# A change to a kernel

A Trainium2 kernel in raw Bass. Each change is traced through the code before it is run; then its result is given, and at the end why.

## The inputs

The reference program's inputs, by name, type and shape:

~~~text
x: float32 [6250, 256]
src: int32 [100000]
dst: int32 [100000]
edge_attr_64: float32 [100000, 64]
L0_gnn_Wq: float32 [256, 256]
L0_gnn_bq: float32 [256]
L0_gnn_Wk: float32 [256, 256]
L0_gnn_bk: float32 [256]
L0_gnn_Wv: float32 [256, 256]
L0_gnn_bv: float32 [256]
L0_gnn_We: float32 [256, 64]
L0_gnn_Wskip: float32 [256, 256]
L0_gnn_bskip: float32 [256]
L0_mix_Wq: float32 [256, 256]
L0_mix_bq: float32 [256]
L0_mix_Wk: float32 [256, 256]
L0_mix_bk: float32 [256]
L0_mix_Wv: float32 [256, 256]
L0_mix_bv: float32 [256]
L0_mix_Wo: float32 [256, 256]
L0_mix_bo: float32 [256]
L0_mix_W1: float32 [256, 1024]
L0_mix_b1: float32 [1024]
L0_mix_W2: float32 [1024, 256]
L0_mix_b2: float32 [256]
L0_mix_ln1_g: float32 [256]
L0_mix_ln1_b: float32 [256]
L0_mix_ln2_g: float32 [256]
L0_mix_ln2_b: float32 [256]
L0_ffn_Wr: float32 [256, 8]
L0_ffn_br: float32 [8]
L0_ffn_W1: float32 [8, 256, 256]
L0_ffn_b1: float32 [8, 256]
L0_ffn_g1: float32 [8, 256]
L0_ffn_be1: float32 [8, 256]
L0_ffn_m1: float32 [8, 256]
L0_ffn_v1: float32 [8, 256]
L0_ffn_W2: float32 [8, 256, 256]
L0_ffn_b2: float32 [8, 256]
L0_ffn_g2: float32 [8, 256]
L0_ffn_be2: float32 [8, 256]
L0_ffn_m2: float32 [8, 256]
L0_ffn_v2: float32 [8, 256]
L0_ffn_Wo: float32 [8, 256, 256]
L0_ffn_bo: float32 [8, 256]
~~~

## The kernel

This version passes the check below. Parts that the changes do not touch are left out, as marked.

~~~python
from contextlib import ExitStack
import numpy as np
import concourse.bass as bass
from concourse import mybir
F32 = mybir.dt.float32
I32 = mybir.dt.int32
F32R = mybir.dt.float32r
ALU = mybir.AluOpType
ACT = mybir.ActivationFunctionType
AX = mybir.AxisListType.X
N, E_, D, ED = 6250, 100000, 256, 64
H, C = 8, 32
T = 125
NT, ET = N // T, E_ // T
BN = 2 * T
NB = N // BN
# ... lines 17 to 19 left out
EP, E2 = ET // 2, 2 * T
SB = 18
STEPS = NB * SB
# ... lines 23 to 43 stand in the diff
R_GNN, R_MKV, R_BO, R_B2, R_G1, R_E1, R_G2, R_E2, R_BR = 0, 1024, 1536, 1792, 2048, 2304, 2560, 2816, 3072
ROWS = 3080
C_BQ, C_B1, C_G1, C_E1, C_FF = 0, 2, 10, 12, 14
COLS = C_FF + 10 * 16
def wait(eng, sem, value):
    if isinstance(value, int) and value <= 0:
        return
    eng.wait_ge(sem, value)
class Order:
    def __init__(self, eng, sem):
        self.eng, self.sem, self.n = eng, sem, 0
# ... lines 55 to 61 left out
def build(nc, a, out):
    ctx = ExitStack()
    with ctx:
        def sb(name, shape, dt=F32):
            return ctx.enter_context(nc.sbuf_tensor(name, shape, dt))
        def sem(name):
# ... lines 68 to 74 stand in the diff
        fence_d = dram("fence_d", (4, 128))
        region_x = sb("region_x", [128, NT * PV])
        early = ExitStack()
# ... lines 78 to 90 stand in the diff
        rows = region_r[0:T, ET * (RW + 2):ET * (RW + 2) + ROWS]
        cols = sb("cols", [128, COLS])
        bns = sb("bns", [128, 2, 2, 16])
        ident = sb("ident", [128, 128])
        blockm = sb("blockm", [128, 128])
# ... lines 96 to 101 stand in the diff
        walk_i = sb("walk_i", [SI, 3, SU], I32)
        walk_s = sb("walk_s", [SI, 6, SU])
        kvbd = sb("kvbd", [128, 2, KV])
        wr = sb("wr", [128, 2, NX])
# ... lines 106 to 112 stand in the diff
        wcat = weights[:, 0:2048].rearrange("p (c n) -> p c n", c=2)
        wmkv = weights[:, 2048:3072].rearrange("p (c n) -> p c n", c=2)
        wcat_p, wmkv_p = ([wx_low[:, at + 3072 * i:at + 3072 * i + size].rearrange("p (c n) -> p c n", c=2) for i in (1, 2)]
# ... lines 116 to 118 left out
        wmq = weights[:, 3072:3584].rearrange("p (c n) -> p c n", c=2)
# ... lines 120 to 123 left out
        assert 3 * 4096 <= ET * (RW + 2) + R_BR
        wxh, wxl = ([w[:, 4096 * i:4096 * (i + 1)].rearrange("p (e c n) -> p e c n", e=NX, c=2) for i in range(3)]
                    for w in (wx_up, wx_low))
        used = [0]
        def carve(start, *shape, parts=128):
            size = int(np.prod(shape))
            if start is not None:
# ... lines 131 to 137 stand in the diff
            names = "abcd"[:len(shape)]
            return flat.rearrange(f"p ({' '.join(names)}) -> p {' '.join(names)}",
# ... lines 140 to 147 stand in the diff
        xnb = carve(None, 2, D, parts=T)
        skp = carve(None, 2, D, parts=T)
        kt = carve(None, 2, D, parts=T)
        krelu = carve(None, 2, D, parts=T)
        kexp = carve(None, 2, D, parts=T)
        kphi = carve(None, 2, D, parts=T)
        vone = carve(None, 2, 2, 129, parts=T)
        zero = carve(None, 129)
        assert used[0] <= 8200
        mxt = carve(0, 2, 2, BN)
        mres = carve(None, 2, D, parts=T)
        mq, mqe, mqp = (carve(None, 2, BN) for _ in range(3))
        mat = carve(None, 2, BN)
        mx1 = carve(None, 2, D, parts=T)
# ... lines 162 to 169 stand in the diff
        mden = rec_tail[:, 6 * D:6 * D + 4 * H].rearrange("p (o t h) -> p o t h", o=2, t=2)
        assert used[0] <= 8200
        wf, wl = region_s[0:SI, 8200:8200 + EP], region_s[0:SI, 8600:8600 + EP]
        wz, wi = region_s[0:SI, 9000:9000 + EP].bitcast(I32), region_s[0:SI, 9400:9400 + EP].bitcast(I32)
        walk_k = sb("walk_k", [SI, 2 * SU], I32)
        dstb = carve(8200, RA, E2, parts=T).bitcast(I32)
        jb_all = carve(None, STEPS, parts=T)
        jneg = carve(None, STEPS, parts=T)
# ... lines 178 to 186 stand in the diff
        assert (RA + RP) * E2 + 2 * D <= 3072
        hott = tail[0:T, 3072:3072 + RA * E2].rearrange("p (r n) -> p r n", r=RA)
        scores = rec[:, :, :].rearrange("p e m -> p (e m)")[:, 0:ET * H]
        sc_a = region_x[:, 0:CE]
        sc_m = region_x[:, CE:2 * CE + 1]
        sc_f = region_s[:, 0:CE]
        CUT = 3072
# ... lines 194 to 202 stand in the diff
        fx2 = carve(None, 2, 2, D, parts=T)
        fxh, fxl = (parts_x[:, i] for i in range(2))
        fh = carve(None, 2, 2, BN)
        fh1h, fh1l, fh2h, fh2l = (parts_h[:, i] for i in range(4))
        fw = carve(None, 2, 2, NX, parts=T)
        fwt = carve(None, 2, BN, parts=NX)
        fyb = carve(None, 2, 2, D, parts=T)
        psum = ctx.enter_context(nc.psum_tensor("psum", [128, 8, 512], F32))
# ... lines 211 to 214 left out
        a_stored = [sem(f"a_stored{u}") for u in range(2)]
# ... lines 216 to 226 left out
        gather_go = sem("gather_go")
        gathered = [sem(f"gathered{r}") for r in range(RK)]
        att_in = [sem(f"att_in{r}") for r in range(RA)]
# ... lines 230 to 237 stand in the diff
        ends_ready, carry_ready, shifted, exped, back, back_out = (
            sem("ends_ready"), sem("carry_ready"), sem("shifted"), sem("exped"), sem("back"), sem("back_out"))
# ... lines 240 to 250 stand in the diff
            sem("f_wt"), sem("f_wtc"), sem("f_h1"), sem("f_r1"), sem("f_h2"), sem("f_r2"), sem("f_y"), sem("f_ya"))
        f_bo, f_bo_done, f_outr = sem("f_bo"), sem("f_bo_done"), sem("f_outr")
        f_wh, f_wl, f_xh, f_r1h, f_r2h = sem("f_wh"), sem("f_wl"), sem("f_xh"), sem("f_r1h"), sem("f_r2h")
        f_stored = [sem(f"f_stored{u}") for u in range(2)]
        CONST_A, CONST_B = 16 * 6, 16 * 9
        block = ctx.enter_context(nc.Block())
        def node_rows(t_expr, k=1):
            return bass.ds(t_expr * T, k * T)
        def tile_pair(ref, place):
            return ref[:, bass.ds(place, 2, CH), :]
# ... lines 261 to 264 left out
        def store_mix(eng, b):
            eng.wait_ge(m_outr, b + 1)
            eng.dma_start(res_d[bass.ds(b * BN, BN), :].rearrange("(t p) d -> p t d", p=T), mout[:, :, :]).then_inc(m_stored, 16)
        def twice(eng, n, body, order=()):
# ... lines 269 to 282 left out
        def _(sp):
# ... lines 284 to 289 left out
            sp.dma_start(rows[:, :], a["rows"]).then_inc(c_a, 16)
# ... lines 291 to 297 left out
            sp.dma_start(walk[0:1, 0, LAGW:LAGW + STEPS], walk_d[0:1, :]).then_inc(walk_in, 16)
            sp.dma_start(walk[0:1, 1, LAGQ:LAGQ + STEPS], walk_d[1:2, :]).then_inc(walk_in, 16)
            sp.dma_start(walk[0:1, 2, LAGP:LAGP + STEPS], walk_d[2:3, :]).then_inc(walk_in, 16)
            with nc.allow_non_contiguous_dma(reason="one row to every partition"):
                sp.dma_start(jb_all, jb_d.rearrange("i s -> (i s)").partition_broadcast(T)).then_inc(walk_in, 16)
            def store_a(t, u):
                sp.wait_ge(xnt_ready, t + 1)
                sp.wait_ge(xnb_ready, t + 1)
# ... lines 306 to 313 stand in the diff
            sp.dma_start(wmq, a["w_mq"].rearrange("(c p) n -> p c n", p=128)).then_inc(c_b, 16)
            sp.dma_start(wmo, a["w_mo"].rearrange("(c p) n -> p c n", p=128)).then_inc(c_b, 16)
            sp.dma_start(wm1, a["w_m1"].rearrange("(c p) n -> p c n", p=128)).then_inc(c_b, 16)
            sp.dma_start(wm2, a["w_m2"].rearrange("(c p) n -> p c n", p=128)).then_inc(c_b, 16)
            for half in range(2):
                sp.dma_start(we[half * ED:(half + 1) * ED, :], a["w_e"]).then_inc(c_b, 16)
            sp.dma_start(iota[:, :], a["iota"]).then_inc(c_b, 16)
# ... lines 321 to 327 stand in the diff
                sp.dma_start(mxt[:, u], xnt_d[:, :, bass.ds(b * BN, BN)].rearrange("c p n -> p c n")).then_inc(m_in[u], 16)
            def load_xn(b, u):
                wait(sp, m_x1, b - 1)
                sp.dma_start(mxn[:, u], xn_d[bass.ds(b * BN, BN), :].rearrange("(t p) d -> p t d", p=T)).then_inc(m_xn_in[u], 16)
            def load_skip(b):
                wait(sp, m_outr, b)
                sp.dma_start(mres[:, :, :], skip_d[bass.ds(b * BN, BN), :].rearrange("(t p) d -> p t d", p=T)).then_inc(m_res_in, 16)
            dst_all = a["dst"]
            sp.wait_ge(walk_in, 64)
            regs = [sp.alloc_register(f"sp_pair{s}") for s in range(SU)]
            late = [sp.alloc_register(f"sp_late{s}") for s in range(SU)]
            def load_dst(k, ra, reg):
# ... lines 340 to 345 stand in the diff
                    k, ra = b * SB + s, s % RA
# ... lines 347 to 352 stand in the diff
                        sp.dma_start(att_b[half * ED:(half + 1) * ED, ra, :], a["attr_t"][:, bass.ds(i * E2, E2)]).then_inc(att_in[ra], 16)
                    if s >= LAGW or not (isinstance(b, int) and b == 0):
                        load_dst(k - LAGW, (s - LAGW) % RA, late[s % SU])
                    if s == 5:
                        load_xn(b, u)
                    if s == 10 and not (isinstance(b, int) and b < 2):
                        load_skip(b - 2)
            with nc.allow_non_contiguous_dma(reason="one row to every partition"):
                twice(sp, NB, b_body)
# ... lines 362 to 367 stand in the diff
            with nc.allow_non_contiguous_dma(reason="replicates dst over the heads"):
                for c in range(CH):
                    for piece, cut in zip(sc_d, (slice(0, CUT), slice(CUT - 1, CE))):
                        sp.dma_start(piece[c * H:(c + 1) * H, :],
                                     dst_flat[c:c + 1, cut].broadcast_to((H, cut.stop - cut.start))).then_inc(dst_in, 16)
                store_mix(sp, NB - 2)
                load_skip(NB - 1)
                store_mix(sp, NB - 1)
                sp.wait_ge(mask_ready, 1)
                sp.wait_ge(m_stored, 16 * NB)
# ... lines 378 to 380 left out
                sp.dma_start(fence[:, 0:4, :], fence_d.rearrange("k (c h) -> h k c", h=H)).then_inc(fence_in, 16)
                sp.wait_ge(carry_ready, 1)
                sp.dma_start(fence_d[0:2, :].rearrange("k (c h) -> h k c", h=H), fence[:, 8:10, :]).then_inc(fence_out, 16)
                sp.wait_ge(fence_out, 32)
                sp.dma_start(ends[:, 4:6], fence_d[0:2, :].rearrange("k p -> p k")).then_inc(fence_in, 16)
# ... lines 386 to 399 stand in the diff
            sp.wait_ge(acc_done, STEPS)
            def load_res(b, u):
                if not (isinstance(b, int) and b < 2):
                    sp.wait_ge(f_xn, b - 1)
                sp.dma_start(fres[:, u], res_d[bass.ds(b * BN, BN), :].rearrange("(t p) d -> p t d", p=T)).then_inc(f_in[u], 16)
            def store_out(b, u):
                sp.wait_ge(f_outr, b + 1)
                sp.dma_start(out[bass.ds(b * BN, BN), :].rearrange("(t p) d -> p t d", p=T), fyb[:, u]).then_inc(f_stored[u], 16)
# ... lines 408 to 420 left out
            sp.wait_ge(f_stored[0], 16 * ((NB + 1) // 2))
            sp.wait_ge(f_stored[1], 16 * (NB // 2))
        @block.gpsimd
        def _(pool):
            pool.dma_start(wz[:, :], a["dst_last"].broadcast_to((SI, EP))).then_inc(last_in, 16)
            nc.gpsimd.iota(wi[:, :], [[T, EP]], base=0, channel_multiplier=0).then_inc(walk_steps, 1)
            nc.gpsimd.iota(walk_k[:, 0:SU], [[T, SU]], base=0, channel_multiplier=T * SU).then_inc(walk_steps, 1)
            nc.gpsimd.iota(walk_k[:, SU:2 * SU], [[1, SU]], base=0, channel_multiplier=SU).then_inc(walk_steps, 1)
            nc.gpsimd.iota(node_i[:, :], [[0, 1]], base=0, channel_multiplier=1).then_inc(walk_steps, 1)
            pool.dma_start(src_t[:, :], a["src_t"]).then_inc(c_walk, 16)
            pool.dma_start(dst_t[:, :], a["dst_t"]).then_inc(c_walk, 16)
            pool.wait_ge(skip_row_ready, 1)
# ... lines 433 to 471 stand in the diff
            pe.wait_ge(c_a, CONST_A)
            pe.wait_ge(zero_ready, 1)
            for c in range(2):
                mm(psum[:, 6 + c, 0:129], zero[:, 0:128], zero[:, :], start=True, stop=False)
            def mm3(to, lhs, rhs, start, stop):
                mm(to, lhs[0], rhs[0], start=start, stop=False)
                mm(to, lhs[0], rhs[1], start=False, stop=False)
# ... lines 479 to 518 left out
            a_body(NT - 2, 0)
            a_body(NT - 1, 1, last_tile=True)
            state(NT - 1, 1)
            for c in range(2):
                last = mm(psum[:, 6 + c, 0:129], zero[:, 0:128], zero[:, :], start=False, stop=True)
            last.then_inc(state_done, 1)
            pe.wait_ge(c_b, CONST_B)
# ... lines 526 to 545 stand in the diff
                wait(pe, mult_done, k - 1)
                for w in range(2):
                    last = mm(psum[0:T, 2 + s % 2, w * D:(w + 1) * D], hott[:, s % RA, w * T:(w + 1) * T],
                              q_all[:, bass.ds(j, 1), :].rearrange("p o d -> p (o d)"), start=True, stop=True)
                last.then_inc(q_done, 1)
            def mix(b, u, g):
                kind = g[0]
                if kind == "q":
                    o = g[1]
                    if o == 0:
                        pe.wait_ge(m_in[u], (b // 2 + 1) * 16 if isinstance(b, int) else (b - u) * 8 + 16)
# ... lines 557 to 615 left out
            regs = [pe.alloc_register(f"pe_tile{s}") for s in range(SU)]
# ... lines 617 to 620 left out
            def b_body(b, u):
                for s in range(SB):
# ... lines 623 to 630 stand in the diff
                    if s in mix_at:
                        mix(b, u, mix_at[s])
# ... lines 633 to 638 stand in the diff
            pe.wait_ge(score_done, STEPS)
            for bt in range(CT):
                wait(pe, turned_out, bt - 3)
                tr(psum[:, bt % 4, 0:T], scores[:, bt * 128:(bt + 1) * 128], ident[0:T, 0:T]).then_inc(turned, 1)
            pe.wait_ge(exped, 1)
            for bt in range(CT):
                wait(pe, back_out, bt - 3)
# ... lines 646 to 654 stand in the diff
                for w in range(2):
                    last = mm(bank, hot[:, s % RA, w, :], pv[:, s, w, 0:PV], start=(w == 0), stop=(w == 1))
# ... lines 657 to 671 stand in the diff
                pe.wait_ge(f_xn, b + 1)
                wait(pe, f_tc, b)
                for t in range(2):
                    for c in range(2):
                        last = tr(psum[:, 6, c * BN + t * T:c * BN + (t + 1) * T], fxn[:, t, c * 128:(c + 1) * 128], ident[0:T, 0:T])
# ... lines 677 to 753 left out
            layer3(NB - 1, NX - 2)
            layer3(NB - 1, NX - 1)
        @block.scalar
        def _(act):
            copy, fn = nc.scalar.copy, nc.scalar.activation
            order = Order(act, act_o)
            def a_body(t, u):
# ... lines 761 to 767 stand in the diff
                    phi_k(t - 1, 1 - u)
            def phi_k(t, u):
# ... lines 770 to 774 left out
            for half in range(2):
                cut = slice(half * 512, (half + 1) * 512)
                copy(wcat_p[0][:, :, cut], wcat[:, :, cut]).then_inc(wa_up, 1)
            copy(wmkv_p[0], wmkv).then_inc(wa_up, 1)
# ... lines 779 to 786 left out
            copy(we_h[:, :], we[:, :]).then_inc(we_parts, 1)
            regs = [act.alloc_register(f"act_pair{s}") for s in range(SU)]
            def upper_att(k, s, turn_of):
                act.wait_ge(att_in[s % RA], turn_of * 32)
                wait(act, e_done, k - RP + 1)
                copy(att_parts[:, s % RP, :], att_b[:, s % RA, :]).then_inc(att_up, 1)
# ... lines 793 to 801 stand in the diff
                order(fn(hott[:, s % RA, :], dstb[:, s % RA, :], ACT.Abs, bias=jneg[:, bass.ds(k, 1)]))
                fn(hott[:, s % RA, :], hott[:, s % RA, :], ACT.Relu, bias=1.0, scale=-1.0).then_inc(hott_ready, 1)
            def mix(b, g):
                if g == "phi":
                    act.wait_ge(m_q, b + 1)
                    for c in range(2):
                        fn(mq[:, c, :], psum[:, 7, c * BN:(c + 1) * BN], ACT.Relu, bias=cols[:, C_BQ + c:C_BQ + c + 1])
                        last = fn(mqe[:, c, :], psum[:, 7, c * BN:(c + 1) * BN], ACT.Exp, bias=cols[:, C_BQ + c:C_BQ + c + 1])
                    last.then_inc(m_exp, 1)
                elif g == "turn":
                    act.wait_ge(m_att, b + 1)
                    copy(mat[:, :, :].rearrange("p c n -> p (c n)"), psum[:, 4, 0:2 * BN]).then_inc(m_at, 1)
# ... lines 814 to 828 left out
            def b_body(b, u):
                for s in range(SB):
                    k = b * SB + s
# ... lines 832 to 839 stand in the diff
                        mix(b, mix_at[s])
                    if s in late_at and not (isinstance(b, int) and b == 0):
# ... lines 842 to 849 stand in the diff
            for g in late_at.values():
                mix(NB - 1, g)
            order.reset()
            act.wait_ge(score_done, STEPS)
            for bt in range(CT):
                act.wait_ge(turned, bt + 1)
                copy(sc_a[:, bt * T:(bt + 1) * T], psum[:, bt % 4, 0:T]).then_inc(turned_out, 1)
            act.wait_ge(shifted, 1)
            fn(sc_a, sc_a, ACT.Exp, scale=SCALE).then_inc(exped, 1)
            sview = rec[:, :, :].rearrange("p (b c) m -> p b c m", c=CH)
            for bt in range(CT):
# ... lines 861 to 876 stand in the diff
            act.wait_ge(acc_done, STEPS)
            def turned_x(b, u):
                act.wait_ge(f_t, b + 1)
                if not (isinstance(b, int) and b < 2):
                    act.wait_ge(f_lg, b)
                    act.wait_ge(f_h1, (b - 1) * NX)
                copy(fxh[:, u].rearrange("p c n -> p (c n)"), psum[:, 6, 0:2 * BN]).then_inc(f_xh, 1)
            def upper_weights(e):
                for i in range(3):
                    copy(wxh[i][:, e].rearrange("p c n -> p (c n)"), wx[i][:, e].rearrange("p c n -> p (c n)")).then_inc(f_wh, 1)
            def relu(done, used, low, ready, bk, to, layer, b, e):
# ... lines 888 to 895 left out
                wait(act, used, n - 1)
                copy(to[:, e % 2].rearrange("p c n -> p (c n)"), fh[:, layer].rearrange("p c n -> p (c n)")).then_inc(ready, 1)
            def e_body(b, u, last_block=False):
                for e in range(NX):
# ... lines 900 to 907 left out
                    if e == 1:
                        act.wait_ge(f_wt, b + 1)
                        copy(fwt[:, u, :], psum[0:NX, 7, 256:256 + BN]).then_inc(f_wtc, 1)
# ... lines 911 to 913 left out
            copy(wr_h[:, :, :], wr[:, :, :]).then_inc(f_wh, 1)
# ... lines 915 to 928 left out
        def _(dve):
            tt, ts, stt = nc.vector.tensor_tensor, nc.vector.tensor_scalar, nc.vector.scalar_tensor_tensor
# ... lines 931 to 986 left out
            nc.vector.memset(walk.rearrange("p w n -> p (w n)"), 0).then_inc(walk_clear, 1)
            order.reset()
            def ln(t, u):
# ... lines 990 to 992 left out
                ts(xn[:, u, :], x_all[:, one, :].rearrange("p o d -> p (o d)"), st[:, 0:1], st[:, 2:3],
                   ALU.subtract, ALU.mult).then_inc(xn_ready, 1)
# ... lines 995 to 997 left out
            def phi_k(t, u):
                dve.wait_ge(kexp_ready, t + 1)
                wait(dve, state_done, t - 1)
                stt(kphi[:, u, :], kexp[:, u, :], 1.0, krelu[:, u, :], ALU.min, ALU.add).then_inc(kphi_ready, 1)
            def tables(t, u, last_tile):
# ... lines 1003 to 1009 stand in the diff
                dve.wait_ge(kv_done, t + 1)
                tt(kv[:, u, :], psum[0:T, 3, :], rows[:, R_GNN + 2 * D:R_GNN + 4 * D], ALU.add).then_inc(gnn_out, 1)
# ... lines 1012 to 1015 left out
                tt(kt[:, u, :], psum[0:T, 4 + u, 0:D], rows[:, R_MKV:R_MKV + D], ALU.add).then_inc(kt_ready, 1)
# ... lines 1017 to 1034 left out
            tt(skip_row, skip_row, rows[:, R_E2:R_E2 + D], ALU.add).then_inc(skip_row_ready, 1)
            order(tt(rows[:, R_B2:R_B2 + D], rows[:, R_B2:R_B2 + D], rows[:, R_E1:R_E1 + D], ALU.add))
            ln(0, 0)
            for half in range(2):
                dve.wait_ge(wa_up, half + 1)
                cut = slice(half * 512, (half + 1) * 512)
                tt(wcat_p[1][:, :, cut], wcat[:, :, cut], wcat_p[0][:, :, cut].bitcast(F32), ALU.subtract).then_inc(wa_low, 1)
# ... lines 1042 to 1055 left out
            dve.wait_ge(state_done, NT + 1)
# ... lines 1057 to 1063 left out
            ts(jneg, jb_all, -1.0, node[:, 0:1], ALU.mult, ALU.subtract).then_inc(jneg_ready, 1)
            order(nc.vector.memset(scores, 0.0))
            order.reset()
            regs = [dve.alloc_register(f"dve_walk{s}") for s in range(SU)]
            score_rows = scores.rearrange("p (e h) -> p e h", h=H)
            dve.wait_ge(we_parts, 1)
            tt(we_l[:, :], we[:, :], we_h[:, :].bitcast(F32), ALU.subtract).then_inc(we_parts, 1)
            def lower_att(k, s):
# ... lines 1072 to 1086 stand in the diff
                dve.wait_ge(red_done, k + 1)
                wait(dve, score_done, k)
                tt(to, to, part[:, s % 3, :].rearrange("p (w h) -> p w h", w=2), ALU.add).then_inc(score_done, 1)
            def mix(b, u, g):
                if g == "phi":
                    dve.wait_ge(m_exp, b + 1)
                    stt(mqp, mqe, 1.0, mq, ALU.min, ALU.add).then_inc(m_phi, 1)
# ... lines 1094 to 1106 left out
                elif g == "sum1":
                    dve.wait_ge(m_o, b + 1)
                    dve.wait_ge(m_xn_in[u], (b // 2 + 1) * 16 if isinstance(b, int) else (b - u) * 8 + 16)
# ... lines 1110 to 1133 left out
                elif g == "add2":
                    dve.wait_ge(m_res_in, (b + 1) * 16)
                    tt(mout[:, :, :], mx2[:, :, :], mres[:, :, :], ALU.add).then_inc(m_outr, 1)
# ... lines 1137 to 1139 left out
            def b_body(b, u):
                for s in range(SB):
                    k = b * SB + s
                    if s % SU == 0:
                        dve.load(regs, walk[0:1, 2, bass.ds(k, SU)])
                    if not (isinstance(b, int) and b == NB - 1 and s + AHEAD_LOW >= SB):
                        lower_att(k + AHEAD_LOW, s + AHEAD_LOW)
                    if s in last_at and not (isinstance(b, int) and b < 2):
                        mix(b - 2, u, last_at[s])
                    if s in late_at and not (isinstance(b, int) and b == 0):
# ... lines 1150 to 1156 stand in the diff
                        keep(k - LAGP, (s - LAGP) % SB, regs[s % SU])
            for s in range(AHEAD_LOW):
                lower_att(s, s)
            twice(dve, NB, b_body, (order,))
            total(STEPS - 1, SB - 1)
            dve.load(regs, walk[0:1, 2, STEPS:STEPS + SU])
# ... lines 1163 to 1177 left out
            dve.wait_ge(dst_in, 16 * 2 * CH)
# ... lines 1179 to 1187 left out
            order(ts(sc_m[:, 1:CE], sc_m[:, 1:CE], BIG, -BIG, ALU.mult, ALU.add))
            for g in [*late_at.values(), *last_at.values()]:
                mix(NB - 1, (NB - 1) % 2, g)
            order.reset()
            dve.wait_ge(turned_out, CT)
            dve.wait_ge(c_walk, 32)
# ... lines 1194 to 1201 stand in the diff
            order(scan(sc_f, m_fwd, sc_a, -BIG, ALU.add, ALU.max))
            order(nc.vector.tensor_copy(ends[:, 0:1], sc_f[:, CE - 1:CE]))
            order(scan(sc_f[:, ::-1], m_bwd, sc_a[:, ::-1], -BIG, ALU.add, ALU.max))
            nc.vector.tensor_copy(ends[:, 1:2], sc_f[:, 0:1]).then_inc(ends_ready, 1)
            dve.wait_ge(fence_in, 16)
            nc.vector.memset(fence[:, 4, 0:1], 0.0)
# ... lines 1208 to 1217 left out
            tt(fence[:, 9, 0:CH - 1], fence[:, 7, 1:CH], fence[:, 4, 1:CH], ALU.add).then_inc(carry_ready, 1)
# ... lines 1219 to 1222 left out
            dve.wait_ge(back, CT)
            order(nc.vector.memset(acc[:, 0:NT // 2, :], 0.0))
            order.reset()
            dve.wait_ge(acc_zero, 1)
            def add(k, s, reg):
                j = dve.snap(reg, min_val=0, max_val=NT - 1)
                dve.wait_ge(sum_done, k + 1)
                wait(dve, acc_done, k)
                to = acc[:, bass.ds(j, 1), :].rearrange("p o f -> p (o f)")
                tt(to, to, psum[0:T, 4 + s % 2, 0:PV], ALU.add).then_inc(acc_done, 1)
            def d_body(it):
                dve.load(regs, walk[0:1, 1, bass.ds(it * SU + LAGQ - LAG, SU)])
                for s in range(SU):
# ... lines 1236 to 1243 stand in the diff
                    if s >= LAG or not (isinstance(it, int) and it == 0):
                        add(k - LAG, s, regs[s])
            d_body(0)
            with dve.Fori(1, SI) as it:
                d_body(it)
            dve.load(regs, walk[0:1, 1, STEPS + LAGQ - LAG:STEPS + LAGQ - LAG + SU])
            for s in range(LAG):
                add(STEPS - LAG + s, s, regs[s])
            dve.wait_ge(acc_done, STEPS)
            def residual(b, u):
                dve.wait_ge(f_in[u], (b // 2 + 1) * 16 if isinstance(b, int) else (b - u) * 8 + 16)
# ... lines 1255 to 1277 left out
            def lower(upper_ready, ready, used, up, low, layer, b, e):
                n = b * NX + e
                dve.wait_ge(upper_ready, n + 1)
                wait(dve, used, n - 1)
# ... lines 1282 to 1285 left out
            def router(b, u):
# ... lines 1287 to 1291 left out
                tt(lg, lg, mx.broadcast_to((T, 2, NX)), ALU.subtract).then_inc(f_sm, 1)
# ... lines 1293 to 1339 left out
            def stored(b):
                dve.wait_ge(f_ya, b * NX + NX)
                dve.sem_inc(f_outr, 1)
# ... lines 1343 to 1383 left out
        "src_t": by_tile(src),
# ... lines 1385 to 1409 left out
~~~

## The check

Each version is built for the chip and then run in the instruction-level simulator with its race detector on. The run must end, and the outputs must be finite and agree with the reference within bounds. A version can fail by a data race, a semaphore race, a deadlock, NaN or inf, wrong values, a read of memory that it has not written, or a refusal by the build. The simulator fills memory that was never written with NaN and refuses most reads of bytes that still belong to an earlier tile.

## Change 1, to the kernel above

~~~diff
--- before.py
+++ after.py
@@ -23,21 +23,21 @@
 SU = 6
 SI = STEPS // SU
 assert STEPS >= EP + NT - 1 and SB % SU == 0
-RK, R, RA, RP = 9, 6, 3, 6
+RK, R, RA, RP = 6, 6, 3, 6
 CH = 16
 CE = E_ // CH
 CT = ET // CH
 RW = H + 2
 PV = D + H
 LAGD = 3
-LAGW = LAGD + 3
+LAGW = 3
 LAGQ = 5
 LAGP = 2
-AHEAD_UP = 4
-AHEAD_LOW = LAGQ + 3
+AHEAD_LOW = 3
+LAGV = 6
 LAG = 2
 KV = 128 + H // 2
-LAGS = 4
+CUT_P = 112
 WALK = STEPS + LAGQ + SU
 BIG = 1.0e30
 SCALE = float(C) ** -0.5
@@ -68,7 +68,7 @@
             return ctx.enter_context(nc.semaphore(name))
         def dram(name, shape, dt=F32):
             return nc.dram_tensor(name, shape, dt).ap()
-        k_tab, v_tab = dram("k_tab", (N, D)), dram("v_tab", (N, D))
+        kv_tab, ve_d = dram("kv_tab", (N, 2 * D)), dram("ve_d", (STEPS, T, 2, D))
         xn_d, xnt_d = dram("xn_d", (N, D)), dram("xnt_d", (2, 128, N))
         skip_d, res_d = dram("skip_d", (N, D)), dram("res_d", (N, D))
         walk_d, jb_d = dram("walk_d", (3, STEPS), I32), dram("jb_d", (SI, SU))
@@ -78,13 +78,13 @@
         with early:
             weights = early.enter_context(nc.sbuf_tensor("weights", [128, 12288], F32))
             region_r = early.enter_context(nc.sbuf_tensor("region_r", [128, ET * (RW + 2) + ROWS], F32))
-            region_s = early.enter_context(nc.sbuf_tensor("region_s", [128, 11400], F32))
+            region_s = early.enter_context(nc.sbuf_tensor("region_s", [128, 11240], F32))
         wx_low = sb("wx_low", [128, 12288], F32R)
         wx_up = sb("wx_up", [128, 12288], F32R)
         sb("rows_tail", [128, ET * (RW + 2) + ROWS - 12288])
         parts_x = sb("parts_x", [128, 2, 2, 2, BN], F32R)
         parts_h = sb("parts_h", [128, 4, 2, 2, BN], F32R)
-        sb("region_s_tail", [128, 11400 - 12 * 2 * BN])
+        sb("region_s_tail", [128, 11240 - 12 * 2 * BN])
         rec = region_r[0:T, 0:ET * RW].rearrange("p (e m) -> p e m", m=RW)
         src_t = region_r[0:T, ET * RW:ET * (RW + 1)].bitcast(I32)
         dst_t = region_r[0:T, ET * (RW + 1):ET * (RW + 2)].bitcast(I32)
@@ -96,6 +96,7 @@
         iota = sb("iota", [T, T])
         we = sb("we", [2 * ED, D])
         idx = sb("idx", [T, RK, 2], I32)
+        kv_more = sb("kv_more", [T, 2, 2, 2 * D])
         part = sb("part", [T, 3, 2 * H])
         node = sb("node", [T, 1])
         node_i = sb("node_i", [T, 1], I32)
@@ -106,7 +107,7 @@
         wr_h, wr_l = sb("wr_h", [128, 2, NX], F32R), sb("wr_l", [128, 2, NX], F32R)
         bo_e = sb("bo_e", [NX, D])
         ends = sb("ends", [128, 8])
-        fence = sb("fence", [H, 10, CH])
+        fence = weights[0:H, 12014:12014 + 10 * CH].rearrange("p (k c) -> p k c", k=10)
         stats = sb("stats", [T, 2, 16])
         ksum = sb("ksum", [128, 2])
         fsm = sb("fsm", [T, 2, 32])
@@ -131,7 +132,7 @@
                 used[0] = start
             at = used[0]
             used[0] += size
-            assert used[0] <= 11400, used
+            assert used[0] <= 11240, used
             flat = region_s[0:parts, at:at + size]
             if len(shape) == 1:
                 return flat
@@ -140,8 +141,8 @@
                                   **{n: s for n, s in zip(names[:-1], shape[:-1])})
         skip_row = rows[:, R_GNN:R_GNN + D]
         x_all = region_x[0:T, 0:NT * D].rearrange("p (t d) -> p t d", t=NT)
-        xstat = sb("xstat", [T, NT, 4])
-        xsix = sb("xsix", [T, 10, 6])
+        xstat = weights[0:T, 12014:12014 + 4 * NT].rearrange("p (t k) -> p t k", t=NT)
+        xsix = weights[0:T, 12014 + 4 * NT:12014 + 4 * NT + 60].rearrange("p (t k) -> p t k", t=10)
         xn = carve(0, 2, D, parts=T)
         xnt = carve(None, 2, 2, T)
         kv = carve(None, 2, 2 * D, parts=T)
@@ -162,8 +163,8 @@
         mx1t = carve(None, 2, BN)
         mh = carve(None, 8, BN)
         my = carve(None, 2, 2, D, parts=T)
-        mout = sb("mout", [T, 2, D])
-        mx2 = sb("mx2", [T, 2, D])
+        mout = rows[:, R_MKV:R_BO].rearrange("p (t d) -> p t d", t=2)
+        mx2 = carve(None, 2, D, parts=T)
         rec_tail = rec[:, :, :].rearrange("p e m -> p (e m)")[:, ET * H:ET * RW]
         mxn = rec_tail[:, 0:4 * D].rearrange("p (u t d) -> p u t d", u=2, t=2)
         matn = rec_tail[:, 4 * D:6 * D].rearrange("p (t d) -> p t d", t=2)
@@ -178,9 +179,9 @@
         walk = carve(None, 3, WALK, parts=1).bitcast(I32)
         q_all = x_all
         tail = weights[:, 8192:12288]
-        kg_a = tail[0:T, 0:6 * 2 * D].rearrange("p (r w d) -> p r w d", r=6, w=2)
-        kg_b = rows[:, 0:3 * 2 * D].rearrange("p (r w d) -> p r w d", r=3, w=2)
-        kg = [kg_a[:, r] for r in range(6)] + [kg_b[:, r] for r in range(3)]
+        kg_a = tail[0:T, 0:3 * 4 * D].rearrange("p (r w d) -> p r w d", r=3, w=2)
+        kg_b = rows[:, 0:4 * D].rearrange("p (w d) -> p w d", w=2)
+        kg = [kg_a[:, r] for r in range(3)] + [kg_b] + [kv_more[:, r] for r in range(2)]
         att_b = weights[:, 0:RA * E2].rearrange("p (r t) -> p r t", r=RA)
         att_parts = wx_low[:, RA * E2:(RA + RP) * E2].rearrange("p (r t) -> p r t", r=RP)
         we_h, we_l = (wx_low[:, (RA + RP) * E2 + i * D:(RA + RP) * E2 + (i + 1) * D] for i in range(2))
@@ -194,9 +195,8 @@
         sc_d = [weights[:, 0:CUT].bitcast(I32), weights[:, 8192:8192 + CE - CUT + 1].bitcast(I32)]
         acc = region_x[0:T, :].rearrange("p (t f) -> p t f", t=NT)
         vg = carve(0, R, 2, D, parts=T)
-        pv = carve(None, R, 2, D + RW, parts=T)
+        pv = carve(None, R, 2, D + H + 1, parts=T)
         hot = carve(None, RA, 2, T, parts=T)
-        att_d = carve(None, RA, E2)
         assert used[0] <= 8200
         fres = carve(12 * 2 * BN, 2, 2, D, parts=T)
         fgn = fxn = carve(None, 2, D, parts=T)
@@ -230,8 +230,8 @@
         dstb_in = [sem(f"dstb_in{r}") for r in range(RA)]
         jneg_ready, we_parts = sem("jneg_ready"), sem("we_parts")
         att_up, att_low = sem("att_up"), sem("att_low")
-        e_done, e_copied, hott_ready, q_done, mult_done, red_done, score_done = (
-            sem("e_done"), sem("e_copied"), sem("hott_ready"), sem("q_done"), sem("mult_done"), sem("red_done"), sem("score_done"))
+        e_done, idx_ready, kv_added, hott_ready, q_done, mult_done, red_done, score_done = (
+            sem("e_done"), sem("idx_ready"), sem("kv_added"), sem("hott_ready"), sem("q_done"), sem("mult_done"), sem("red_done"), sem("score_done"))
         turned, turned_out = sem("turned"), sem("turned_out")
         dst_in, mask_ready = sem("dst_in"), sem("mask_ready")
         fence_out, fence_in = sem("fence_out"), sem("fence_in")
@@ -240,11 +240,11 @@
         last_in, walk_steps, walk_ready, walk_out, walk_in = (
             sem("last_in"), sem("walk_steps"), sem("walk_ready"), sem("walk_out"), sem("walk_in"))
         rec_ready, walk_clear = sem("rec_ready"), sem("walk_clear")
-        att_zero, acc_zero = sem("att_zero"), sem("acc_zero")
+        acc_zero = sem("acc_zero")
+        ve_stored = [sem(f"ve_stored{r}") for r in range(RK)]
         meta_ready = sem("meta_ready")
         v_in = [sem(f"v_in{r}") for r in range(R)]
-        attv_in = [sem(f"attv_in{r}") for r in range(RA)]
-        ev_done, pv_ready, sum_done, acc_done = sem("ev_done"), sem("pv_ready"), sem("sum_done"), sem("acc_done")
+        hot_ready, pv_ready, sum_done, acc_done = sem("hot_ready"), sem("pv_ready"), sem("sum_done"), sem("acc_done")
         f_in = [sem(f"f_in{u}") for u in range(2)]
         f_xn, f_t, f_tc, f_lg, f_sm, f_ex, f_w = sem("f_xn"), sem("f_t"), sem("f_tc"), sem("f_lg"), sem("f_sm"), sem("f_ex"), sem("f_w")
         f_wt, f_wtc, f_h1, f_r1, f_h2, f_r2, f_y, f_ya = (
@@ -306,8 +306,7 @@
                 sp.dma_start(xn_d[node_rows(t), :], xnb[:, u, :]).then_inc(a_stored[u], 16)
                 sp.dma_start(xnt_d[:, :, node_rows(t)].rearrange("c p n -> p c n"), xnt[:, u]).then_inc(a_stored[u], 16)
                 sp.wait_ge(gnn_out, t + 1)
-                for i, tab in enumerate((k_tab, v_tab)):
-                    sp.dma_start(tab[node_rows(t), :], kv[:, u, i * D:(i + 1) * D]).then_inc(a_stored[u], 16)
+                sp.dma_start(kv_tab[node_rows(t), :], kv[:, u, :]).then_inc(a_stored[u], 16)
                 sp.dma_start(skip_d[node_rows(t), :], skp[:, u, :]).then_inc(a_stored[u], 16)
             twice(sp, NT, store_a)
             sp.wait_ge(mkv_done, NT)
@@ -321,7 +320,7 @@
             sp.dma_start(wr[:, :, :], a["w_r"].rearrange("(c p) n -> p c n", p=128)).then_inc(c_b, 16)
             sp.dma_start(bo_e[:, :], a["bo_e"]).then_inc(c_b, 16)
             for u in range(2):
-                sp.wait_ge(a_stored[u], 16 * 5 * (NT // 2))
+                sp.wait_ge(a_stored[u], 16 * 4 * (NT // 2))
             sp.wait_ge(state_ready, 1)
             def load_mix(b, u):
                 wait(sp, m_x1, b - 1)
@@ -340,6 +339,11 @@
                 i = sp.snap(reg, min_val=0, max_val=EP - 1)
                 wait(sp, hott_ready, k - RA + 1)
                 sp.dma_start(dstb[:, ra, :], dst_all[bass.ds(i * E2, E2)].partition_broadcast(T)).then_inc(dstb_in[ra], 16)
+            def store_ve(k, s):
+                sp.wait_ge(kv_added, k + 1)
+                for cut in (slice(0, CUT_P), slice(CUT_P, T)):
+                    sp.dma_start(ve_d[bass.ds(k, 1), cut].rearrange("o p w d -> p (o w) d"),
+                                 kg[s % RK][cut, :, D:2 * D]).then_inc(ve_stored[s % RK], 16)
             def b_body(b, u):
                 load_mix(b, u)
                 for s in range(SB):
@@ -347,6 +351,8 @@
                     if s % SU == 0:
                         sp.load(regs, walk[0:1, 0, bass.ds(k + LAGW, SU)])
                         sp.load(late, walk[0:1, 0, bass.ds(k, SU)])
+                    if s >= LAGV or not (isinstance(b, int) and b == 0):
+                        store_ve(k - LAGV, (s - LAGV) % SB)
                     i = sp.snap(regs[s % SU], min_val=0, max_val=EP - 1)
                     wait(sp, att_low, k - RA + 1)
                     for half in range(2):
@@ -362,6 +368,8 @@
                 sp.load(late, walk[0:1, 0, STEPS:STEPS + SU])
                 for s in range(LAGW):
                     load_dst(STEPS - LAGW + s, (STEPS - LAGW + s) % RA, late[s])
+                for s in range(LAGV):
+                    store_ve(STEPS - LAGV + s, SB - LAGV + s)
             load_skip(NB - 2)
             sp.wait_ge(score_done, STEPS)
             dst_flat = a["dst"].rearrange("(c n) -> c n", c=CH)
@@ -386,14 +394,15 @@
                 for i, name in enumerate(("w_x1", "w_x2", "w_xo")):
                     sp.dma_start(wx[i].rearrange("p e c n -> p (e c) n"),
                                  a[name].rearrange("(k p) n -> p k n", p=128)).then_inc(c_ff, 16)
-            sp.wait_ge(back_out, CT)
+            for r in range(RK):
+                sp.wait_ge(ve_stored[r], 32 * (STEPS // RK))
+            sp.wait_ge(exped, 1)
             def d_body(it):
-                sp.load(regs, walk[0:1, 0, bass.ds(it * SU + LAGW, SU)])
                 for s in range(SU):
-                    k, ra = it * SU + s, s % RA
-                    i = sp.snap(regs[s], min_val=0, max_val=EP - 1)
-                    wait(sp, ev_done, k - RA + 1)
-                    sp.dma_start(att_d[0:ED, ra, :], a["attr_t"][:, bass.ds(i * E2, E2)]).then_inc(attv_in[ra], 16)
+                    k = it * SU + s
+                    wait(sp, pv_ready, k - R + 1)
+                    for cut in (slice(0, CUT_P), slice(CUT_P, T)):
+                        sp.dma_start(vg[cut, s], ve_d[bass.ds(k, 1), cut].rearrange("o p w d -> p (o w) d")).then_inc(v_in[s], 16)
             d_body(0)
             with sp.Fori(1, SI) as it:
                 d_body(it)
@@ -433,39 +442,28 @@
             def a_body(t, u):
                 pool.wait_ge(xn_ready, t + 1)
                 if not (isinstance(t, int) and t < 2):
-                    pool.wait_ge(a_stored[u], (t - u) * 40)
+                    pool.wait_ge(a_stored[u], (t - u) * 32)
                 nc.gpsimd.tensor_tensor(xnb[:, u, :], xn[:, u, :], rows[:, R_BO:R_BO + D], ALU.add)
                 x_t = x_all[:, bass.ds(t, 1), :].rearrange("p o d -> p (o d)")
                 nc.gpsimd.tensor_tensor(x_t, x_t, skip_row, ALU.add).then_inc(xnb_ready, 1)
             twice(pool, NT, a_body)
             for u in range(2):
-                pool.wait_ge(a_stored[u], 16 * 5 * (NT // 2))
+                pool.wait_ge(a_stored[u], 16 * 4 * (NT // 2))
             def b_body(b):
                 for s in range(SB):
                     k, r = b * SB + s, s % RK
-                    pool.wait_ge(e_copied, k + 1)
+                    pool.wait_ge(idx_ready, k + 1)
+                    wait(pool, ve_stored[r], (b * (SB // RK) + s // RK) * 32)
                     pool.sem_inc(gather_go, 1)
                     for w in range(2):
                         nc.gpsimd.indirect_dma_start(
-                            kg[r][:, w, :], None, k_tab, bass.IndirectOffsetOnAxis(idx[:, r, w:w + 1], 0), compute_op=ALU.add
+                            kg[r][:, w, :], None, kv_tab, bass.IndirectOffsetOnAxis(idx[:, r, w:w + 1], 0)
                         ).then_inc(gathered[r], 16)
             b_body(0)
             with pool.Fori(1, NB) as b:
                 b_body(b)
             pool.wait_ge(back, CT)
             nc.gpsimd.memset(acc[:, NT // 2:NT, :], 0.0).then_inc(acc_zero, 1)
-            def d_body(it):
-                for s in range(SU):
-                    pool.wait_ge(meta_ready, it * SU + s + 1)
-                    pool.sem_inc(gather_go, 1)
-                    for w in range(2):
-                        nc.gpsimd.indirect_dma_start(
-                            vg[:, s, w, :], None, v_tab,
-                            bass.IndirectOffsetOnAxis(pv[:, s, w, D + H + 1:D + RW].bitcast(I32), 0), compute_op=ALU.add
-                        ).then_inc(v_in[s], 16)
-            d_body(0)
-            with pool.Fori(1, SI) as it:
-                d_body(it)
         @block.tensor
         def _(pe):
             mm, tr = nc.tensor.matmul, nc.tensor.transpose
@@ -526,20 +524,13 @@
             pe.wait_ge(state_ready, 1)
             def eproj_parts(k, s):
                 pe.wait_ge(att_low, k + 1)
-                wait(pe, e_copied, k - 1)
+                wait(pe, kv_added, k - 1)
                 for w in range(2):
                     to = psum[0:T, s % 2, w * D:(w + 1) * D]
                     att = att_parts[:, s % RP, w * T:(w + 1) * T]
                     mm(to, att, we_h[:, :], start=True, stop=False)
                     last = mm(to, att, we_l[:, :], start=False, stop=True)
                 last.then_inc(e_done, 1)
-            def eproj(k, s, turn_of):
-                pe.wait_ge(attv_in[s % RA], turn_of * 16)
-                wait(pe, meta_ready, k - 1)
-                for w in range(2):
-                    last = mm(psum[0:T, s % 2 * 2 + w, 0:D], att_d[:, s % RA, w * T:(w + 1) * T],
-                              we[:, :], start=True, stop=True)
-                last.then_inc(ev_done, 1)
             def qprod(k, s, reg):
                 j = pe.snap(reg, min_val=0, max_val=NT - 1)
                 pe.wait_ge(hott_ready, k + 1)
@@ -623,8 +614,8 @@
                     k = b * SB + s
                     if s % SU == 0:
                         pe.load(regs, walk[0:1, 1, bass.ds(k, SU)])
-                    eproj_parts(k, s)
                     if s >= LAGQ or not (isinstance(b, int) and b == 0):
+                        eproj_parts(k - LAGQ, (s - LAGQ) % SB)
                         qprod(k - LAGQ, (s - LAGQ) % SB, regs[s % SU])
                     if s in late_at and not (isinstance(b, int) and b == 0):
                         mix(b - 1, 1 - u, late_at[s])
@@ -633,6 +624,7 @@
             twice(pe, NB, b_body)
             pe.load(regs, walk[0:1, 1, STEPS:STEPS + SU])
             for s in range(LAGQ):
+                eproj_parts(STEPS - LAGQ + s, SB - LAGQ + s)
                 qprod(STEPS - LAGQ + s, SB - LAGQ + s, regs[s])
             for g in late_at.values():
                 mix(NB - 1, 0, g)
@@ -646,9 +638,8 @@
                 if bt < 4:
                     pe.wait_ge(turned_out, CT)
                 tr(psum[0:T, bt % 4, 0:128], sc_a[:, bt * T:(bt + 1) * T], ident[:, :]).then_inc(back, 1)
-            pe.wait_ge(back_out, CT)
-            pe.wait_ge(att_zero, 1)
             def sums(k, s):
+                pe.wait_ge(hot_ready, k + 1)
                 pe.wait_ge(pv_ready, k + 1)
                 bank = psum[0:T, 4 + s % 2, 0:PV]
                 wait(pe, acc_done, k - 1)
@@ -657,15 +648,10 @@
                 last.then_inc(sum_done, 1)
             def d_body(it):
                 for s in range(SU):
-                    k = it * SU + s
-                    eproj(k, s, it * (SU // RA) + s // RA + 1)
-                    if s >= LAGS or not (isinstance(it, int) and it == 0):
-                        sums(k - LAGS, (s - LAGS) % SU)
+                    sums(it * SU + s, s)
             d_body(0)
             with pe.Fori(1, SI) as it:
                 d_body(it)
-            for s in range(SU - LAGS, SU):
-                sums(STEPS - SU + s, s)
             pe.wait_ge(c_ff, 48)
             pe.wait_ge(acc_done, STEPS)
             def prelude(b, u):
@@ -761,7 +747,7 @@
                 act.wait_ge(xn_turned, t + 1)
                 wait(act, mkv_done, t - 1)
                 if not (isinstance(t, int) and t < 2):
-                    act.wait_ge(a_stored[u], (t - u) * 40)
+                    act.wait_ge(a_stored[u], (t - u) * 32)
                 copy(xnt[:, u].rearrange("p c n -> p (c n)"), psum[:, u, 0:2 * T])
                 copy(xnt_h[:, u].rearrange("p c n -> p (c n)"), psum[:, u, 0:2 * T]).then_inc(xnt_ready, 1)
                 if not (isinstance(t, int) and t == 0):
@@ -793,9 +779,7 @@
             def start_edges(k, s, reg):
                 i = act.snap(reg, min_val=0, max_val=EP - 1)
                 wait(act, red_done, k - RK + 1)
-                copy(idx[:, s % RK, :], src_t[:, bass.ds(i * 2, 2)])
-                act.wait_ge(e_done, k + 1)
-                copy(kg[s % RK], psum[0:T, s % 2, :].rearrange("p (w d) -> p w d", w=2)).then_inc(e_copied, 1)
+                copy(idx[:, s % RK, :], src_t[:, bass.ds(i * 2, 2)]).then_inc(idx_ready, 1)
             def one_hot(k, s, turn_of):
                 act.wait_ge(dstb_in[s % RA], turn_of * 16)
                 wait(act, q_done, k - RA + 1)
@@ -832,8 +816,7 @@
                     if s % SU == 0:
                         act.load(regs, walk[0:1, 0, bass.ds(k + LAGW, SU)])
                     start_edges(k, s, regs[s % SU])
-                    if not (isinstance(b, int) and b == NB - 1 and s + AHEAD_UP >= SB):
-                        upper_att(k + AHEAD_UP, s + AHEAD_UP, b * (SB // RA) + (s + AHEAD_UP) // RA + 1)
+                    upper_att(k, s, b * (SB // RA) + s // RA + 1)
                     if s >= LAGD or not (isinstance(b, int) and b == 0):
                         one_hot(k - LAGD, (s - LAGD) % SB, b * (SB // RA) + s // RA)
                     if s in mix_at:
@@ -842,8 +825,6 @@
                         mix(b - 1, late_at[s])
                     if s == 14 and not (isinstance(b, int) and b < 2):
                         store_mix(act, b - 2)
-            for s in range(AHEAD_UP):
-                upper_att(s, s, s // RA + 1)
             twice(act, NB, b_body, (order,))
             for s in range(LAGD):
                 one_hot(STEPS - LAGD + s, SB - LAGD + s, STEPS // RA)
@@ -861,16 +842,14 @@
                 act.wait_ge(back, bt + 1)
                 copy(sview[:, bt, :, 0:H], psum[0:T, bt % 4, 0:128].rearrange("p (c h) -> p c h", c=CH)).then_inc(back_out, 1)
             act.wait_ge(back_out, CT)
-            act.wait_ge(rec_ready, 2)
+            act.wait_ge(rec_ready, 1)
             def d_body(it):
                 act.load(regs, walk[0:1, 2, bass.ds(it * SU + LAGP, SU)])
                 for s in range(SU):
                     k = it * SU + s
                     place = act.snap(regs[s], min_val=0, max_val=ET - CH - 1)
                     wait(act, sum_done, k - R + 1)
-                    copy(pv[:, s, :, D:D + RW], tile_pair(rec, place))
-                    act.wait_ge(ev_done, k + 1)
-                    copy(vg[:, s, :, :], psum[0:T, s % 2 * 2:s % 2 * 2 + 2, 0:D]).then_inc(meta_ready, 1)
+                    copy(pv[:, s, :, D:D + H + 1], tile_pair(rec, place)[:, :, 0:H + 1]).then_inc(meta_ready, 1)
             d_body(0)
             with act.Fori(1, SI) as it:
                 d_body(it)
@@ -1003,7 +982,7 @@
                 dve.wait_ge(sq_done, t + 1)
                 dve.wait_ge(xnb_ready, t + 1)
                 if not (isinstance(t, int) and t < 2):
-                    dve.wait_ge(a_stored[u], (t - u) * 40)
+                    dve.wait_ge(a_stored[u], (t - u) * 32)
                 x_t = x_all[:, bass.ds(t, 1), :].rearrange("p o d -> p (o d)")
                 order(tt(skp[:, u, :], psum[0:T, 2, 0:D], x_t, ALU.add))
                 tt(x_t, psum[0:T, 2, D:2 * D], rows[:, R_GNN + D:R_GNN + 2 * D], ALU.add).then_inc(sq_read, 1)
@@ -1072,15 +1051,22 @@
                 dve.wait_ge(att_up, k + 1)
                 below = att_parts[ED:2 * ED, s % RP, :]
                 tt(below, att_b[ED:2 * ED, s % RA, :], below.bitcast(F32), ALU.subtract).then_inc(att_low, 1)
-            def multiply(k, s, turn_of):
+            def add_edges(k, s, turn_of):
                 dve.wait_ge(gathered[s % RK], turn_of * 32)
+                dve.wait_ge(e_done, k + 1)
+                rows4 = kg[s % RK].rearrange("p w (i d) -> p w i d", i=2)
+                tt(rows4, rows4, psum[0:T, s % 2, :].rearrange("p (w d) -> p w d", w=2).unsqueeze(2).broadcast_to((T, 2, 2, D)),
+                   ALU.add).then_inc(kv_added, 1)
+            def multiply(k, s):
+                dve.wait_ge(kv_added, k + 1)
                 dve.wait_ge(q_done, k + 1)
-                flat = kg[s % RK].rearrange("p w d -> p (w d)")
-                tt(flat, flat, psum[0:T, 2 + s % 2, :], ALU.mult).then_inc(mult_done, 1)
+                keys = kg[s % RK][:, :, 0:D]
+                tt(keys, keys, psum[0:T, 2 + s % 2, :].rearrange("p (w d) -> p w d", w=2), ALU.mult).then_inc(mult_done, 1)
             def total(k, s):
                 dve.wait_ge(mult_done, k + 1)
                 wait(dve, score_done, k - 2)
-                nc.vector.tensor_reduce(part[:, s % 3, :], kg[s % RK].rearrange("p w (h c) -> p (w h) c", c=C),
+                nc.vector.tensor_reduce(part[:, s % 3, :].rearrange("p (w h) -> p w h", w=2),
+                                        kg[s % RK][:, :, 0:D].rearrange("p w (h c) -> p w h c", c=C),
                                         AX, ALU.add).then_inc(red_done, 1)
             def keep(k, s, reg):
                 to = tile_pair(score_rows, dve.snap(reg, min_val=0, max_val=ET - CH - 1))
@@ -1150,7 +1136,8 @@
                         mix(b - 1, 1 - u, late_at[s])
                     if s in mix_at:
                         mix(b, u, mix_at[s])
-                    multiply(k, s, b * (SB // RK) + s // RK + 1)
+                    add_edges(k, s, b * (SB // RK) + s // RK + 1)
+                    multiply(k, s)
                     if s >= 1 or not (isinstance(b, int) and b == 0):
                         total(k - 1, (s - 1) % SB)
                     if s >= LAGP or not (isinstance(b, int) and b == 0):
@@ -1194,8 +1181,6 @@
             dve.wait_ge(turned, CT)
             by_place = rec[:, :, :].rearrange("p (b c) m -> p c b m", c=CH)
             nc.vector.tensor_copy(by_place[:, :, :, H], dst_t[:, :].rearrange("p (c b) -> p c b", c=CH)).then_inc(rec_ready, 1)
-            nc.vector.tensor_copy(by_place[:, :, :, H + 1].bitcast(I32), src_t[:, :].rearrange("p (c b) -> p c b", c=CH)).then_inc(rec_ready, 1)
-            nc.vector.memset(att_d[ED:2 * ED].rearrange("p r t -> p (r t)"), 0.0).then_inc(att_zero, 1)
             dve.wait_ge(m_stored, 16 * NB)
             scan = nc.vector.tensor_tensor_scan
             m_fwd, m_bwd = sc_m[:, 0:CE], sc_m[:, 1:CE + 1][:, ::-1]
@@ -1236,8 +1221,8 @@
                     k = it * SU + s
                     dve.wait_ge(meta_ready, k + 1)
                     wait(dve, sum_done, k - RA + 1)
-                    for w in range(2):
-                        ts(hot[:, s % RA, w, :], iota[:, :], jb_all[:, bass.ds(k, 1)], pv[:, s, w, D + H:D + H + 1], ALU.add, ALU.is_equal)
+                    stt(hot[:, s % RA], iota[:, :].unsqueeze(1).broadcast_to((T, 2, T)), jb_all[:, bass.ds(k, 1)],
+                        pv[:, s, :, D + H:D + H + 1].broadcast_to((T, 2, T)), ALU.add, ALU.is_equal).then_inc(hot_ready, 1)
                     dve.wait_ge(v_in[s], it * 32 + 32)
                     tt(pv[:, s, :, 0:D].rearrange("p w (h c) -> p w h c", h=H), vg[:, s].rearrange("p w (h c) -> p w h c", h=H),
                        pv[:, s, :, D:PV].unsqueeze(3).broadcast_to((T, 2, H, C)), ALU.mult).then_inc(pv_ready, 1)
~~~

### Trace

1. Hunks in order.
   - Constants: RK 9→6, LAGW 6→3, AHEAD_UP and LAGS removed, AHEAD_LOW 8→3, LAGV=6, CUT_P=112.
   - DRAM: `kv_tab` replaces two tables; `ve_d` (450,125,2,256) is new.
   - SBUF: region_s is cut to 11240, `kv_more` added; `fence`, `xstat`, `xsix` move to weights column 12014, `mout` to rows, `mx2` to region_s.
   - `kg`: slots 0–2 in `tail`, 3 in `rows`, 4–5 in `kv_more`. `att_d` goes and `pv` narrows.
   - Semaphores: `idx_ready`, `kv_added`, `ve_stored[6]`, `hot_ready`.
   - SP: one table store, `store_ve`, a new D loop loading `vg` from `ve_d`.
   - Pool: plain gathers of k|v rows; the D gathers go.
   - PE: `eproj_parts` at lag 5; `eproj` goes from D.
   - ACT: `start_edges` only writes `idx`; `upper_att` has no lead.
   - DVE: `add_edges`; `multiply` and `total` on keys; one `stt` for `hot`.

2. Carved space. STEPS=25·18=450, WALK=461. From 8200: dstb 750, jb_all 450, jneg 450, walk 1383 end at 11233, within 11240. The mix set is 1000+512+1500+500+512+500+2000+1024=7548, plus mx2 512=8060, under 8200. Phase D is 3072+6·2·265=6252, plus 750=7002. All asserts hold.

3. Total SBUF. The large regions are 12288+12680+11240+13200=49408 words. The printed small tensors sum to about 3821 words with `kv_more` 2048. That is 53229 words, 212916 bytes, against about 208 KiB. It fits by 76 bytes before any padding. The stack says about 208 KiB usable and lines are left out, so a small risk stays open here.

4. Moved tensors. `hott` ends at tail 3072+750=3822, which is weights column 12014. xstat+xsix end at 12274 and fence at 12174, inside 12288. `wcat_p` and `wmkv_p` in the aliasing wx_low end by 9216 and `xnt_l` at 10216, so phase A's use of wx_low does not touch 12014. `mout` sits at rows 1024:1536, past kg slot 3 (rows 0:1024). These places are clear of `hott` and kg slot 3; `fence` lies on `xstat`, but `xstat` is last read in phase A and `fence` is written after the scores.

5. Gather slot reuse. For k=6, r=0, Pool waits `idx_ready` ≥7, which ACT gives after `red_done` ≥1, so key reads of step 0 are done. Pool also waits `ve_stored[0]` ≥32, so both pieces of step 0's store are done. At k=444: b=24, s=12, wait (72+2)·32=2368, 74 stores. The next store on that semaphore cannot be issued until this gather is added, so the count is unambiguous. `multiply` writes columns 0:256 while the store reads 256:512, which are disjoint.

6. Does the new lag deadlock? ACT at k needs `red_done` ≥k−5, DVE's `total(k−6)` at position k−5. DVE at k does `lower_att(k+3)`, needing ACT at k+3, which needs `total(k−3)` at position k−2. PE position k+5 does `eproj_parts(k)` then `qprod(k)`, so `e_done` comes where `q_done` already did. ACT's `upper_att(k)` needs `e_done` ≥k−5, from PE position k−1; formerly `upper_att(k+4)` needed `e_done` ≥k−1 from PE position k−2+... 

7. Correction of that last count: formerly `upper_att(k+4)` waited for `e_done` ≥ k−1, from `eproj_parts(k−2)` at PE position k−2. Now it is PE position k−1, one later. PE k−1 needs `hott` of k−6 (ACT position k−3), `att_low` of k−6, and mixes at positions up to k−2, whose ACT parts are placed by tables that are left out. SP at k stores step k−6, needing DVE position k−6. `load_skip` at s=10 thus needs DVE position 4 of the block; where `add2` sits is left out too. No cycle shows in the printed lines.

8. New operands. `add_edges` reads SBUF `kg` and one PSUM bank, broadcast over i, in a [T,2,2,256] shape: one PSUM input, which is legal. Bank s%2 is reused by PE after `wait(pe, kv_added, k - 1)`, so step k−2 has been read. The `stt` reads iota, jb_all and pv, all in SBUF from partition 0. Pool touches no PSUM.

9. Phase D. SP waits all `ve_stored[r]` ≥32·75=2400 before reading `ve_d`, so the DRAM read follows the writes. `vg[s]` is refilled after `pv_ready` ≥k−5; `v_in[s]` reaches it·32+32 with two loads a turn, and the following turn waits on `pv_ready`. `pv` waits `sum_done`, `hot` waits `sum_done` ≥k−2 and signals `hot_ready`, on which PE waits. With `eproj` gone, so are waits on `back_out` in SP and PE. SP has `exped`; PE's banks 4–5 are not the banks 0–3 of the turns. That stays ordered.

10. Next question: what waits for the last `store_ve` reads of `kg` before those columns are rewritten? In the loop, position k=449 stores step 443. The tail stores steps 444–449; 444, 445 and 446 are in slots 0, 1, 2, which are weights[0:125, 8192:11264]. Pool's waits cover stores only through step 443 (those for gather k cover k−6). After the tail, SP runs `load_skip(NB - 2)`, `sp.wait_ge(score_done, STEPS)`, then the broadcast DMAs into `sc_d`.

11. `sc_d[1]` is `weights[:, 8192:8192 + CE - CUT + 1]`, with CE=6250: columns 8192:11371, on all 128 partitions after 16 turns. It overwrites slots 0–2 entirely, values included. `score_done`=450 follows `keep`, `total`, `multiply`, `kv_added`; none of these follows a `ve_stored` increment of steps 444–446. `m_outr`, awaited by `load_skip`, does not either. The waits `sp.wait_ge(ve_stored[r], 32 * (STEPS // RK))` stand only after the `sc_d`, fence and expert weight loads.

12. Does the shared SP queue close it? The Trainium skill's DMA page says nothing orders DMAs across the 16 engines, and that only the completion semaphore gives an author order. The 112-partition store spreads over 16 engines and the 13-row piece over 13, while an 8-row broadcast uses other splits, so the same bytes are read and written by different engines. In wall time the stores of 444–446 probably finish first, but no edge says so. A write after an unfinished read is left unordered on every schedule.

13. Weighing. The first fault met is the `sc_d[1]` write over `kg` slots 0–2 while their last stores to `ve_d` have no awaited completion. Timing would probably leave the values right, so the expected report is from the race detector. Left over are the narrow SBUF total and the hidden mix tables. The version is forecast to fail with a data race, unless the detector counts DMAs of one queue as ordered.

Verdict before the run: it fails with a data race (chance of passing: 21 in 100).

### Result

The version failed with a data race.

~~~text
RaceCondition: Single-core race (core 0)
WRITE(weights) without proper synchronization with prior op READ(weights) that updates ve_stored0 to 2384, but this WRITE only waited on ve_stored0 >= 2368. Both are SDMA packets (numbered per (queue, engine) ring, over the whole run, in the order their producers registered them): prior is packets on HWDGE queue of SP (qSPDynamicHW) engines 0,1,2,3,4,5,6,7,8,9,10,11,12,13,14,15 (#2537 on engine 0); current is packets on HWDGE queue of SP (qSPDynamicHW) engines 0,1,2,3,4,5,6,7 (#2551 on engine 0): the two DMAs spray these bytes over their engines differently (or the simulator does not know whic [cut]
Prior Instruction I-2472 :  SP DMACopy wait:S[kv_added]>=445 out=[dt.float32@ve_d_set+28416000:[[256, 224], [1, 1], [1, 256]]] in=[dt.float32@weights_set+8448:[[12288, 112], [512, 2], [1, 256]]] queue=qSPDynamicHW mode=Copy oob_is_err=True cce_op=AluOpType.bypass single_packet=False ant_dge_precooked=False  update:S[ve_stored0]+=16
Current Instruction I-2493 :  SP DMACopy out=[dt.int32@weights_set+8192:[[12288, 8], [1, 3179]]] in=[dt.int32@in_dst_set+3071:[[0, 8], [1, 3179]]] queue=qSPDynamicHW mode=Copy oob_is_err=True cce_op=AluOpType.bypass single_packet=False ant_dge_precooked=True  update:S[dst_in]+=16
~~~

## Trying a fix

Steps 10 to 12: I-2472 waits kv_added>=445, so it is step 444's 112-partition store, raising ve_stored0 to 2384; I-2493 is the first sc_d[1] broadcast, covered only to 2368. Moving the six final ve_stored waits before both broadcasts covers every slot and piece.

~~~diff
--- before.py
+++ after.py
@@ -373,4 +373,6 @@
             load_skip(NB - 2)
             sp.wait_ge(score_done, STEPS)
+            for r in range(RK):
+                sp.wait_ge(ve_stored[r], 32 * (STEPS // RK))
             dst_flat = a["dst"].rearrange("(c n) -> c n", c=CH)
             with nc.allow_non_contiguous_dma(reason="replicates dst over the heads"):
@@ -395,6 +397,4 @@
                     sp.dma_start(wx[i].rearrange("p e c n -> p (e c) n"),
                                  a[name].rearrange("(k p) n -> p k n", p=128)).then_inc(c_ff, 16)
-            for r in range(RK):
-                sp.wait_ge(ve_stored[r], 32 * (STEPS // RK))
             sp.wait_ge(exped, 1)
             def d_body(it):
~~~

Each ve_stored semaphore ends at 75 stores of 32, or 2400, and SP has issued them all before these waits, so no cycle arises. Slots 0 to 2 are then read out before sc_d or the expert weights overwrite them, and the later ve_d loads stay covered by queue program order. The remaining risk is a fault in phase D or around the moved fence and mout that the first race hid; the printed waits appear to order those. Chance of passing: 80 in 100.

The patched version passed the check.

The run confirms the cause and the cure: final counts of 2400 are awaited before `sc_d` is written, and no second fault showed; the patched version was not run on a chip. Given up is any overlap of the last stores with the `sc_d` loads. The later `ve_d` loads are covered because SP issues them after these waits; the order of the queue alone would not cover them. Only slots 0 to 2 lie under `sc_d[1]`, so by the printed lines the waits for slots 3 to 5 could have stayed at the later place; that is not run, and the place of `wx` is left out.

## Why change 1 failed

The rule that decides the case is in the Trainium skill's DMA page: nothing orders DMAs across engines, and only the completion semaphore does.

In the passing kernel the same `sc_d` write was safe: the last reads of these slots were DVE multiplies and reductions, which `score_done` follows.

A chip could store node numbers as values; how often is not run. After the store of step 444 SP awaits `kv_added` of five more steps (after that of 446, of three) and the last `score_done`, so it is likely rare.

The trace in hindsight. The forecast was right, and steps 10 to 12 decided it. Step 3 is false in a number. In step 3 the printed small tensors sum to 3725 words with `NX` 8 (4096=8·2·256), not 3821, so the margin before padding, against about 212,800 bytes, is about 300 bytes, not 76. Left-out lines and padding stayed unknown there; the build settles that doubt. Step 7 rested on left-out mix tables; the patched version, which keeps that schedule, shows no deadlock. Step 12's "probably finish first" was a guess on timing, not run. The trace named no second fault.

To carry over. When a change makes a DMA the last reader of a buffer that is later reused, check that the overwriting instruction, DMA or compute, is ordered after that reader's full completion count, directly or through another engine's wait, including the iterations drained after the loop. A semaphore from compute readers does not cover it, unless their engine had itself waited for that count, directly or through another engine's wait, before raising it. A later DMA's write is safe without such a wait where each byte's read and write run in one ring, that is one queue of one engine, in that order; here the two DMAs spread over 16 and 8 engines.
